# A change to a kernel

A Trainium2 kernel in Tile. Each change is traced through the code before it is run; then its result is given, and at the end why.

## The inputs

The reference program's inputs, by name, type and shape:

~~~text
L0_attn_x: float32 [2, 1024, 128]
L0_attn_Wq: float32 [128, 128]
L0_attn_Wk: float32 [128, 128]
L0_attn_Wv: float32 [128, 128]
L0_attn_Wo: float32 [128, 128]
L0_attn_W_down_kv: float32 [128, 32]
L0_attn_W_up_k: float32 [32, 128]
L0_attn_W_up_v: float32 [32, 128]
L0_ffn_router_w: float32 [160, 128]
L0_ffn_expert_bias: float32 [160]
L0_ffn_w_gate: float32 [160, 64, 128]
L0_ffn_w_down: float32 [160, 128, 64]
L0_ffn_w_gate_shared: float32 [64, 128]
L0_ffn_w_down_shared: float32 [128, 64]
L1_attn_M_init: float32 [128, 128]
L1_attn_eta_w: float32 [128]
L1_attn_eta_b: float32 [1]
L1_attn_alpha_w: float32 [128]
L1_attn_alpha_b: float32 [1]
L1_attn_gate_w: float32 [128]
L1_attn_gate_b: float32 [1]
L1_attn_vg_w1: float32 [128, 128]
L1_attn_vg_w2: float32 [128, 128]
L1_ffn_gate_w: float32 [8, 128]
L1_ffn_w13_weight: float32 [8, 512, 128]
L1_ffn_w2_weight: float32 [8, 128, 256]
~~~

## The kernel

This version passes the check below. Parts that the changes do not touch are left out, as marked.

~~~python
from contextlib import ExitStack
import concourse.bass as bass
import concourse.tile as tile
from concourse import mybir
from concourse.masks import make_identity
from concourse._compat import with_exitstack
F32 = mybir.dt.float32
I32 = mybir.dt.int32
AF = mybir.ActivationFunctionType
ALU = mybir.AluOpType
AX = mybir.AxisListType
PSUM = bass.MemoryType.PSUM
P = 128
B, S = 2, 1024
T = B * S
NT = T // P
NB = T // 512
NH, HD, DL = 16, 8, 32
NG = NH // 4
KT = S // P
CLAMP = 10000.0
DECAY = 0.01 * 0.01
SCALE = 1.0 / (128.0**0.5 + 1e-08)
NE, INTER0 = 160, 64
ROUTED_SCALE = 2.5
SENT = 12
SOME = 96
MORE = 128
PAGES = NE + MORE
FAR = -3.0e38
ONE = 32 * P * PAGES
ROUND = 1.5 * 2.0**23
CH = 64
NCH = S // CH
NE1, INTER1 = 8, 256
EPS = 1e-05
LIMIT = 2000.0
def attention_general(tc, small, xnT, wq_sb, wk_sb, wv_sb, wdn_sb, wuk_sb, wuv_sb, wo_sb,
                      ident, x_sb, ln_stats):
    nc = tc.nc
    with tc.tile_pool(name="gaw", bufs=1) as aw, tc.tile_pool(name="ga2", bufs=2) as a2, \
            tc.tile_pool(name="gps_s", bufs=2, space=PSUM) as ps_s, \
            tc.tile_pool(name="gps_t", bufs=2, space=PSUM) as ps_t, \
            tc.tile_pool(name="gps_o", bufs=1, space=PSUM) as ps_o, \
            tc.tile_pool(name="gps_m", bufs=1, space=PSUM) as ps_m:
        NF = 2 * S - P
        dec = aw.tile([P, NF], F32, tag="dec", name="dec")
        nc.gpsimd.iota(dec, pattern=[[-1, NF]], base=S - P, channel_multiplier=1,
                       allow_small_or_imprecise_dtypes=True)
        nc.scalar.activation(dec, dec, AF.Abs)
        nc.scalar.activation(dec, dec, AF.Exp, scale=-DECAY)
        for b in range(B):
            qT = aw.tile([P, NG, S], F32, tag="qT", name=f"qT_{b}")
            kT = aw.tile([P, NG, S], F32, tag="kT", name=f"kT_{b}")
            vv = aw.tile([P, KT, NG * P], F32, tag="vv", name=f"vv_{b}")
            for blk in range(2):
                cols = slice(b * S + blk * 512, b * S + (blk + 1) * 512)
                own = slice(blk * 512, (blk + 1) * 512)
                for g in range(NG):
                    pq = ps_t.tile([P, 512], F32, tag="t", name="pq")
                    nc.tensor.matmul(pq, wq_sb[:, g, :], xnT[:, cols], start=True, stop=True)
                    nc.scalar.mul(qT[:, g, own], pq, SCALE)
                pkv = ps_m.tile([P, 512], F32, tag="m", name="pkv")
                nc.tensor.matmul(pkv, wk_sb, xnT[:, cols], start=True, stop=False)
                nc.tensor.matmul(pkv, wv_sb, xnT[:, cols], start=False, stop=True)
                kvT = a2.tile([P, 512], F32, tag="kvT", name="kvT")
                nc.vector.tensor_copy(kvT, pkv)
                pl = ps_m.tile([DL, 512], F32, tag="m", name="pl")
                nc.tensor.matmul(pl, wdn_sb, kvT, start=True, stop=True)
                latT = a2.tile([DL, 512], F32, tag="latT", name="latT")
                nc.vector.tensor_copy(latT, pl)
                for g in range(NG):
                    pk = ps_t.tile([P, 512], F32, tag="t", name="pk")
                    nc.tensor.matmul(pk, wuk_sb[:, g, :], latT, start=True, stop=True)
                    nc.vector.tensor_copy(kT[:, g, own], pk)
                for i in range(4):
                    pv = ps_t.tile([P, 512], F32, tag="t", name="pv")
                    nc.tensor.matmul(pv, latT[:, i * P : (i + 1) * P], wuv_sb, start=True, stop=True)
                    nc.scalar.copy(vv[:, 4 * blk + i, :], pv)
            def scores(qt, h, rs):
                g, j = divmod(h, 4)
                rows = slice(32 * j, 32 * j + 32)
                sc = ps_s.tile([P, S], F32, tag="s", name="sc")
# ... lines 84 to 87 left out
                e = a2.tile([P, S], F32, tag="e", name="e", bufs=3)
                nc.vector.tensor_scalar(e, sc, -CLAMP, CLAMP, ALU.max, ALU.min)
                m = small.tile([P, 1], F32, tag="m", name="m")
# ... lines 91 to 93 left out
                nm = small.tile([P, 1], F32, tag="nm", name="nm")
# ... lines 95 to 97 left out
            def turned(e):
                et = a2.tile([P, KT, P], F32, tag="et", name="et", bufs=5)
                for c in range(2):
                    pt = ps_t.tile([P, 4, P], F32, tag="t", name="pt_e")
                    for i in range(4):
                        kt = 4 * c + i
                        nc.tensor.transpose(pt[:, i, :], e[:, kt * P : (kt + 1) * P], ident)
                    nc.scalar.copy(et[:, 4 * c : 4 * c + 4, :], pt)
                return et
            def values(g, o_ps, ets):
                for kt in range(KT):
                    for j in range(4):
                        c = (4 * g + j) * 32
                        nc.tensor.matmul(o_ps[32 * j : 32 * j + 32, g, :], vv[:, kt, c : c + 32],
                                         ets[j][:, kt, :], start=(kt == 0), stop=(kt == KT - 1))
            def projected(qt, o_ps, rs):
                t = b * KT + qt
                ri = small.tile([P, NH], F32, tag="ri", name="ri")
                nc.vector.reciprocal(ri, rs)
                rb = a2.tile([P, NH, 32], F32, tag="rb", name="rb", bufs=1)
                nc.gpsimd.tensor_copy(rb, ri.unsqueeze(2).to_broadcast([P, NH, 32]))
                pr = ps_m.tile([P, NG, P], F32, tag="m", name="pr")
                for g in range(NG):
                    nc.tensor.transpose(pr[:, g, :], rb[:, 4 * g : 4 * g + 4, :], ident)
                r_sb = a2.tile([P, NG, P], F32, tag="r_sb", name="r_sb", bufs=1)
                nc.scalar.copy(r_sb, pr)
                oT = a2.tile([P, NG, P], F32, tag="oT", name="oT")
                nc.vector.tensor_mul(oT, o_ps, r_sb)
                po = ps_m.tile([P, P], F32, tag="m", name="po")
# ... lines 127 to 134 left out
            for n in range(len(todo) + 1):
                if n < len(todo):
                    qt, h = todo[n]
                    if h == 0:
                        state[qt] = (ps_o.tile([P, NG, P], F32, tag="o", name="o_ps"),
                                     small.tile([P, NH], F32, tag="rs", name="rs"), [])
# ... lines 141 to 149 left out
def attention_bounded(tc, small, xnT, wq_sb, wkc, wvc, wo_sb, ident, x_sb, ln_stats,
                      route0, scattered):
    nc = tc.nc
    with tc.tile_pool(name="bw", bufs=1) as bw, tc.tile_pool(name="bk", bufs=1) as bk, \
            tc.tile_pool(name="bv", bufs=2) as bv, tc.tile_pool(name="bq", bufs=3) as bq, \
            tc.tile_pool(name="be", bufs=4) as be, tc.tile_pool(name="bo", bufs=2) as bo, \
            tc.tile_pool(name="ps_a", bufs=2, space=PSUM) as ps_a, \
            tc.tile_pool(name="ps_b", bufs=4, space=PSUM) as ps_b, tc.manual_schedule():
        def btile(shape, name):
            return bw.tile(shape, F32, tag=name, name=name)
# ... lines 160 to 165 left out
        pos = be.tile([P, S], F32, tag="e", name="pos")
        nc.gpsimd.iota(pos, pattern=[[1, S]], base=0, channel_multiplier=0,
                       allow_small_or_imprecise_dtypes=True)
        up = btile([P, S], "up")
        nc.scalar.activation(up, pos, AF.Exp, scale=c_p)
        dn = btile([P, S], "dn")
        nc.scalar.activation(dn, pos, AF.Exp, scale=c_n)
# ... lines 173 to 177 left out
        vvs = [bv.tile([P, KT, NH + 1, 16], F32, tag="vv", name=f"vv{b}") for b in range(B)]
# ... lines 179 to 184 left out
        def pair(name):
            return ps_a.tile([P, 2, 512], F32, tag="a", name=name)
        def keys(b, g):
            kl[b, g] = bk.tile([P, S], F32, tag=f"kl{g}", name=f"kl{b}{g}")
            ku[b, g] = bk.tile([P, S], F32, tag=f"ku{g}", name=f"ku{b}{g}")
# ... lines 190 to 198 left out
            else:
                for blk in range(2):
                    own = slice(blk * 512, (blk + 1) * 512)
                    raw = bq.tile([P, 512], F32, tag="raw", name="kraw", bufs=2)
# ... lines 203 to 205 left out
        def values(b):
            pv = pair("pv")
            for i in range(KT):
                t = b * KT + i
                nc.tensor.matmul(pv[:, i // 4, (i % 4) * P : (i % 4 + 1) * P],
                                 xnT[:, t * P : (t + 1) * P], wvc, start=True, stop=True)
            for h in range(2):
                nc.scalar.copy(vvs[b][:, 4 * h : 4 * h + 4, 0:NH, 0:HD],
                               pv[:, h, :].rearrange("p (a h d) -> p a h d", a=4, d=HD))
        def queries(u):
            b, qb, g = units[u]
            own = slice(qb * 512, (qb + 1) * 512)
            pq = ps_b.tile([P, 512], F32, tag="b", name="pq")
            nc.tensor.matmul(pq, wq_sb[:, g, :], xnT[:, b * S + qb * 512 : b * S + (qb + 1) * 512],
                             start=True, stop=True)
            ql[u] = bq.tile([P, 512], F32, tag="ql", name="ql")
            qu[u] = bq.tile([P, 512], F32, tag="qu", name="qu")
            mp[u] = bq.tile([P, 4, 4, 2], F32, tag="mp", name="mp")
# ... lines 224 to 226 left out
            else:
                raw = bq.tile([P, 512], F32, tag="raw", name="qraw", bufs=2)
# ... lines 229 to 231 left out
        def shift(u):
            pm = ps_b.tile([P, 512], F32, tag="b", name="pm")
            for i in range(4):
                nc.tensor.transpose(pm[:, i * P : (i + 1) * P],
                                    pad[:, i, :, :].rearrange("p a b -> p (a b)"), ident)
            ms = bq.tile([P, 512], F32, tag="raw", name="ms", bufs=2)
            nc.scalar.copy(ms, pm)
            nc.gpsimd.tensor_add(qu[u], qu[u], ms)
            nc.gpsimd.tensor_add(ql[u], ql[u], ms)
# ... lines 241 to 255 left out
        def tile_of(u, k):
            return (4 * units[u][1] + k - FIRST) % KT
        FIRST = 4
        def rows_of(half, j):
            return slice(64 * half + 32 * j, 64 * half + 32 * j + 32)
        def other(u):
# ... lines 262 to 271 left out
            eo[u] = be.tile([P, 4, 512], F32, tag="eo", name="eo", bufs=1)
            for half in range(2):
                nc.scalar.activation(eo[u][:, 2 * half : 2 * half + 2, :], ps[half], AF.Exp)
        def exps(u, k, half):
            b, qb, g = units[u]
            kt = tile_of(u, k)
            if half == 1:
                es[u, k] = be.tile([P, 4, 512], F32, tag="e", name="e")
            e = es[u, k]
            ps = [ps_b.tile([P, 512], F32, tag="b", name="sb") for _ in range(2)]
# ... lines 282 to 289 left out
            def after():
                for j in range(2):
                    nc.scalar.activation(e[:, 2 * half + j, :], ps[j], AF.Exp)
            return todo, after
        def whole(u, k):
            cols = slice((k - FIRST) * P, (k - FIRST + 1) * P)
            nc.vector.copy_predicated(es[u, k][:, :, cols],
                                      upp.bitcast(I32).unsqueeze(1).to_broadcast([P, 4, P]),
                                      eo[u][:, :, cols])
        def both(*work):
            work = [w for w in work if w]
            for n in range(0, max((len(w[0]) for w in work), default=0), 2):
                for w in work:
                    for out, lhs, rhs in w[0][n : n + 2]:
                        nc.tensor.matmul(out, lhs, rhs, start=True, stop=True)
            for w in work:
                w[1]()
        def product(u, k):
# ... lines 308 to 310 left out
            o_ps = ps_b.tile([P, 512], F32, tag="b", name="o_ps")
# ... lines 312 to 316 left out
            if k == 1:
                od[u] = bo.tile([P, 512], F32, tag="od", name="od")
                nc.scalar.copy(od[u], o_ps)
            elif k == 2:
                os[u] = bo.tile([P, 512], F32, tag="o", name="o")
# ... lines 322 to 324 left out
            else:
                part = bo.tile([P, 512], F32, tag="part", name="part", bufs=1)
# ... lines 327 to 330 left out
        def sums(u):
            ps = ps_b.tile([P, 512], F32, tag="b", name="ps_r")[:, 0:16]
            for i in range(4):
                nc.tensor.matmul(ps[:, 4 * i : 4 * i + 4], os[u][:, i * P : (i + 1) * P],
                                 ident[:, HD::32], start=True, stop=True)
            ri = bo.tile([P, 16], F32, tag="ri", name="ri")
            nc.vector.reciprocal(ri, ps)
            ris[u] = bo.tile([P, 16, 32], F32, tag="rb", name="rb", bufs=1)
            nc.gpsimd.tensor_copy(ris[u], ri.unsqueeze(2).to_broadcast([P, 16, 32]))
        def divided(u):
            b, qb, g = units[u]
            pd = ps_b.tile([P, 512], F32, tag="b", name="pd")
            for i in range(4):
                nc.tensor.transpose(pd[:, i * P : (i + 1) * P],
                                    ris[u][:, 4 * i : 4 * i + 4, :].rearrange("p a b -> p (a b)"),
                                    ident)
            oT[g] = os[u]
            if g < NG - 1:
                oT[g] = bo.tile([P, 512], F32, tag=f"oT{g}", name=f"oT{g}", bufs=1)
            nc.vector.tensor_mul(oT[g], os[u], pd)
        def projected(u, po):
            b, qb, g = units[u]
            for i in range(4):
                for k in range(NG):
                    nc.tensor.matmul(po[:, i * P : (i + 1) * P], oT[k][:, i * P : (i + 1) * P],
                                     wo_sb[:, k, :], start=(k == 0), stop=(k == NG - 1))
            t = b * KT + 4 * qb
            nc.vector.tensor_add(x_sb[:, t : t + 4, :], x_sb[:, t : t + 4, :],
                                 po.rearrange("p (a b) -> p a b", a=4))
            for i in range(4):
                ln_stats(t + i)
        LEAD, N, U = 11, 9, len(units)
        when = [1, 2, 3, 4, 5, 6, 7, 8, 9, 10, 11, 12, 13, 14, 15, 16]
        routes = [route0(i, lambda name: ps_b.tile([P, 512], F32, tag="b", name=name))
                  for i in range(NB - 1)]
        sent = [scattered(i, 0, 32 if i < NB - 2 else SENT) for i in range(NB - 1)]
        keys(0, 0)
        queries(0)
        end = N * U
# ... lines 370 to 414 left out
def model(ctx, tc, x, wq, wk, wv, wo, wdown, wupk, wupv, rw, ebias, wg, wd, wgs, wds,
          m0, etaalpha, eta_b, alpha_b, gw, gate_b, vg1, vg2, gw1, w13, w2, out):
    nc = tc.nc
    const = ctx.enter_context(tc.tile_pool(name="const", bufs=1))
    def cst(shape, name):
        return const.tile(shape, F32, tag=name, name=name)
    def load(ap, shape, name):
        w = cst(shape, name)
        nc.sync.dma_start(w, ap)
        return w
# ... lines 425 to 430 left out
    ones = cst([P, P], "ones")
# ... lines 432 to 436 left out
    small = ctx.enter_context(tc.tile_pool(name="small", bufs=4))
    def ln_stats(t):
        st = small.tile([P, 6], F32, tag="st", name=f"st_{t}")
        nc.vector.bn_stats(st, x_sb[:, t, :])
        nc.vector.bn_aggr(mv[:, t, :], st)
    def ln_rstd():
        nc.scalar.activation(rstd, mv[:, :, 1], AF.Sqrt, bias=eps_t)
        nc.vector.reciprocal(rstd, rstd)
    def ln_block(psum, xnT, blk, xn_of):
        pt = psum.tile([P, 4, P], F32, tag="m", name="pt")
        for i in range(4):
            t = 4 * blk + i
            xn = xn_of(t)
            nc.vector.tensor_scalar(xn, x_sb[:, t, :], mv[:, t, 0:1], rstd[:, t : t + 1],
                                    ALU.subtract, ALU.mult)
            nc.tensor.transpose(pt[:, i, :], xn, ident)
        nc.scalar.copy(xnT[:, blk * 512 : (blk + 1) * 512], pt.rearrange("p a b -> p (a b)"))
# ... lines 454 to 456 left out
    fd = ctx.enter_context(tc.tile_pool(name="fd", bufs=1, space=bass.MemoryType.DRAM))
    xs = fd.tile([P * PAGES, P], F32, tag="xs", name="xs")
    ys = fd.tile([P * PAGES, P], F32, tag="ys", name="ys")
    wt = fd.tile([P * NE, P], F32, tag="wt", name="wt")
    l0w = ExitStack()
    rt = l0w.enter_context(tc.tile_pool(name="rt", bufs=1))
    def rtile(shape, name, dtype=F32):
        return rt.tile(shape, dtype, tag=name, name=name)
    U32 = mybir.dt.uint32
    tri = rtile([P, P], "tri")
    nc.gpsimd.memset(tri, float(PAGES))
    nc.gpsimd.affine_select(tri, tri, [[1, P]], ALU.is_ge, 0.0, base=-1, channel_multiplier=-1)
    nc.vector.scalar_tensor_tensor(tri, ident, float(ONE), tri, ALU.mult, ALU.add)
    ahead = rtile([P, P], "ahead")
    nc.gpsimd.memset(ahead, float(PAGES))
    one_e = rtile([P, NE], "one_e")
    nc.gpsimd.memset(one_e, 1.0)
    page = rtile([P, 1], "page")
    nc.gpsimd.iota(page, pattern=[[0, 1]], base=NE, channel_multiplier=1,
                   allow_small_or_imprecise_dtypes=True)
    floor_t = rtile([P, 1], "floor_t")
    nc.gpsimd.memset(floor_t, -0.5 - 0.5 / (P * PAGES))
    rows = rtile([P, NE], "rows")
    nc.gpsimd.memset(rows, 0.0)
    cur = rtile([P, NE], "cur")
    nc.gpsimd.iota(cur, pattern=[[1, NE]], base=1, channel_multiplier=0,
                   allow_small_or_imprecise_dtypes=True)
    at = rtile([P, NE], "at")
    nc.gpsimd.tensor_copy(at, cur)
    given = rtile([P, 1], "given")
    nc.gpsimd.memset(given, float(NE))
    minus = rtile([P, 1], "minus")
    nc.gpsimd.memset(minus, -1.0)
    idx = rtile([P, NT, 8], "idxu", U32)
    ec = rtile([P, NB], "ec")
    xn_ = [rtile([P, 4, P], f"xn0{i}") for i in range(NB - 1)]
    pr_ = [rtile([P, 4, NE], f"pr{i}") for i in range(NB - 1)]
    key_ = [rtile([P, 4, NE], f"key{i}") for i in range(NB - 1)]
    m8_ = [rtile([P, 4, 8], f"m8{i}") for i in range(NB - 1)]
    m8s_ = [rtile([P, 4, 8], f"m8s{i}") for i in range(NB - 1)]
    x0T = rtile([P, 512], "x0T")
    mask = rtile([P, 4, NE], "mask")
    macc = rtile([P, 2, NE], "macc")
    crossed = rtile([P, 4, NE], "crossed")
    small_e = [rtile([P, NE], f"small_e{n}") for n in range(4)]
    small_t = [rtile([P, 4], f"small_t{n}") for n in range(4)]
    between = rtile([1, 1], "between")
    scatters = []
    def route0(i, psum):
        xn, pr, key, m8, m8s = xn_[i], pr_[i], key_[i], m8_[i], m8s_[i]
        t0 = 4 * i
        var, mean = mv[:, t0 : t0 + 4, 1], mv[:, t0 : t0 + 4, 0]
# ... lines 509 to 526 left out
        for j in range(4):
            nc.tensor.transpose(pt[:, j * P : (j + 1) * P], xn[:, j, :], ident)
        nc.scalar.copy(x0T, pt)
        yield
        for h in range(2):
            pl = psum("pl_f")[:, 0 : 2 * NE].rearrange("p (a e) -> p a e", a=2)
            for j in range(2):
                k = 2 * h + j
                nc.tensor.matmul(pl[:, j, :], x0T[:, k * P : (k + 1) * P], rw_sb,
                                 start=True, stop=False)
                nc.tensor.matmul(pl[:, j, :], ones[0:1, :], bias_sb[0:1, :],
                                 start=False, stop=True)
            nc.vector.tensor_scalar(pr[:, 2 * h : 2 * h + 2, :], pl, -80.0, -1.0,
                                    ALU.max, ALU.mult)
            yield
        nc.scalar.activation(pr, pr, AF.Exp)
        nc.scalar.activation(pr, pr, AF.Identity, scale=-1.0, bias=minus)
        yield
        for j in range(4):
            nc.vector.max(m8[:, j, :], pr[:, j, :])
            nc.vector.match_replace(mask[:, j, :], m8[:, j, :], pr[:, j, :], 0.0)
            if j == 1:
                yield
        nc.vector.tensor_scalar(mask, mask, -0.5, None, ALU.is_ge)
        yield
        nc.gpsimd.tensor_add(macc[:, 0, :], mask[:, 0, :], mask[:, 1, :])
        nc.gpsimd.tensor_add(macc[:, 1, :], macc[:, 0, :], mask[:, 2, :])
        yield
        sums = [mask[:, 0, :], macc[:, 0, :], macc[:, 1, :]]
        pn = psum("pn_r")[:, 0:NE]
        nc.tensor.matmul(pn, ones, sums[2], start=True, stop=False)
        nc.tensor.matmul(pn, ones, mask[:, 3, :], start=False, stop=True)
        count_e, more_e, cum, e1 = small_e
        nc.vector.tensor_add(count_e, pn, rows)
        for h in range(2):
            pv = psum("pv_r")[:, 0 : 2 * NE].rearrange("p (a e) -> p a e", a=2)
            for j in range(2):
                k = 2 * h + j
                nc.tensor.matmul(pv[:, j, :], tri, mask[:, k, :], start=True, stop=False)
                if k:
                    nc.tensor.matmul(pv[:, j, :], ahead, sums[k - 1], start=False, stop=False)
                nc.tensor.matmul(pv[:, j, :], ones[0:1, :], at[0:1, :], start=False, stop=True)
            own = slice(2 * h, 2 * h + 2)
            nc.scalar.copy(key[:, own, :], pv)
            nc.scalar.activation(crossed[:, own, :], pv, AF.Identity, scale=1.0 / (P * PAGES),
                                 bias=floor_t)
            yield
        nc.vector.tensor_scalar(more_e, count_e, 1.0 / P, -0.5 - 0.5 / P, ALU.mult, ALU.add)
        nc.vector.tensor_scalar(more_e, more_e, ROUND, -ROUND, ALU.add, ALU.add)
        nc.vector.tensor_scalar(more_e, more_e, 0.0, None, ALU.max)
        nc.vector.tensor_tensor_scan(cum, more_e, more_e, given, ALU.add, ALU.max)
        nc.vector.tensor_sub(e1, cum, cur)
        far = rows
        nc.vector.scalar_tensor_tensor(far, e1, (P * PAGES - 1.0) * 32, more_e,
# ... lines 581 to 591 left out
        for j in range(4):
            nc.vector.max(m8s[:, j, :], key[:, j, :])
        nc.vector.tensor_scalar(idx[:, t0 : t0 + 4, :], m8s, -1.0 - ONE, None, ALU.add)
        nc.vector.scalar_tensor_tensor(rows, more_e, -float(P), count_e, ALU.mult, ALU.add)
        nc.vector.scalar_tensor_tensor(e1, more_e, 1.0, e1, ALU.is_ge, ALU.mult)
        nc.vector.tensor_add(cur, cur, e1)
        nc.vector.scalar_tensor_tensor(at, rows, float(PAGES), cur, ALU.mult, ALU.add)
        nc.vector.tensor_copy(given, cum[:, NE - 1 : NE])
# ... lines 600 to 602 left out
    def scattered(i, first, end):
        for n in range(first, end):
            j, k = divmod(n, 8)
            nc.gpsimd.memset(between, 0.0)
            s = nc.gpsimd.indirect_dma_start(
                xs, bass.IndirectOffsetOnAxis(ap=idx[:, 4 * i + j, k : k + 1], axis=0),
                xn_[i][:, j, :], None).ins
            tc.declare_no_dep(s, group="rows", reason="no row is given out twice")
            tc.add_to_no_dep_group("rows", s)
            scatters.append(s)
            yield
    with tc.tile_pool(name="aw", bufs=1) as aw:
        def aload(ap, shape, name):
            w = aw.tile(shape, F32, tag=name, name=name)
            nc.sync.dma_start(w, ap)
            return w
# ... lines 619 to 626 left out
        bias_sb = load(ebias.partition_broadcast(P), [P, NE], "bias_sb")
# ... lines 628 to 655 left out
        xnT = aw.tile([P, T], F32, tag="xnT", name="xnT")
        wkc = aw.tile([P, NG, P], F32, tag="wkc", name="wkc")
        wvc = aw.tile([P, P], F32, tag="wvc", name="wvc")
        with tc.tile_pool(name="a0", bufs=2) as a0, \
                tc.tile_pool(name="ps_0", bufs=2, space=PSUM) as ps_0:
            wkv = a0.tile([P, P], F32, tag="wkv", name="wkv")
            nc.vector.tensor_add(wkv, wk_sb, wv_sb)
            pw = ps_0.tile([P, P], F32, tag="m", name="pw")
            nc.tensor.transpose(pw, wkv, ident)
            wkvT = a0.tile([P, P], F32, tag="wkvT", name="wkvT")
            nc.vector.tensor_copy(wkvT, pw)
            pw1 = ps_0.tile([DL, P], F32, tag="m", name="pw1")
            nc.tensor.matmul(pw1, wdn_sb, wkvT, start=True, stop=True)
            w1T = a0.tile([DL, P], F32, tag="w1T", name="w1T")
            nc.vector.tensor_copy(w1T, pw1)
            pwk = ps_0.tile([P, NG * P], F32, tag="m", name="pwk")
            nc.tensor.matmul(pwk, w1T, wuk_sb.rearrange("p a b -> p (a b)"), start=True, stop=True)
            nc.vector.tensor_copy(wkc.rearrange("p a b -> p (a b)"), pwk)
            pwv = ps_0.tile([P, P], F32, tag="m", name="pwv")
# ... lines 675 to 677 left out
            sqw = a0.tile([P, NG * P], F32, tag="sqw", name="sqw")
            nn = a0.tile([P, 2, NH], F32, tag="nn", name="nn")
# ... lines 680 to 684 left out
            pn = ps_0.tile([P, 2 * NH], F32, tag="m", name="pn_w")
            nc.tensor.matmul(pn, ones, nn.rearrange("p a b -> p (a b)"), start=True, stop=True)
            n1 = a0.tile([1, 2 * NH], F32, tag="n1", name="n1")
            nc.vector.tensor_copy(n1, pn[0:1, :])
            n2 = a0.tile([1, NH], F32, tag="n2", name="n2")
            nc.vector.tensor_mul(n2, n1[:, 0:NH], n1[:, NH : 2 * NH])
            nc.vector.tensor_scalar(n2, n2, (LIMIT / (SCALE * P)) ** 2, None, ALU.is_lt)
            fl = aw.tile([1, 1], I32, tag="fl", name="fl")
            nc.vector.tensor_reduce(fl, n2, AX.X, ALU.min)
            for blk in range(NB):
                ln_block(ps_0, xnT, blk, lambda t: a0.tile([P, P], F32, tag="xn", name=f"xn_{t}"))
# ... lines 696 to 700 left out
        with cond.Else():
            attention_general(tc, small, xnT, wq_sb, wk_sb, wv_sb, wdn_sb, wuk_sb, wuv_sb, wo_sb,
                              ident, x_sb, ln_stats)
            with tc.tile_pool(name="ps_r", bufs=4, space=PSUM) as ps_r:
                for i in range(NB - 1):
                    for _ in route0(i, lambda name: ps_r.tile([P, 512], F32, tag="r", name=name)):
# ... lines 707 to 709 left out
    with tc.tile_pool(name="fw", bufs=1) as fw, tc.tile_pool(name="fs", bufs=3) as fs, \
            tc.tile_pool(name="ps_g", bufs=4, space=PSUM) as ps_g, \
            tc.tile_pool(name="ps_o", bufs=1, space=PSUM) as ps_o, \
            tc.tile_pool(name="ps_s", bufs=3, space=PSUM) as ps_s:
        def ftile(shape, name):
            return fw.tile(shape, F32, tag=name, name=name)
        def side(shape, name):
            return ps_s.tile(shape, F32, tag="s", name=name)
        cD1 = fd.tile([KT, NE1 * B * P], F32, tag="cD1", name="cD1")
        l0b = ExitStack()
        l0p = l0b.enter_context(tc.tile_pool(name="l0p", bufs=1))
        wg_sb = l0p.tile([P, NE * INTER0], F32, tag="wg_sb", name="wg_sb")
        nq = NE * INTER0 // 4
        wdr = wd.rearrange("(n p) d -> p n d", p=P)
        wd_sb = l0p.tile([P, NE // 2, P], F32, tag="wd_sb", name="wd_sb")
# ... lines 725 to 728 left out
        nc.gpsimd.iota(prow, pattern=[[0, 1]], base=0, channel_multiplier=1,
                       allow_small_or_imprecise_dtypes=True)
# ... lines 731 to 736 left out
        def shared(i):
# ... lines 738 to 741 left out
            xT = fs.tile([P, 512], F32, tag="xsh", name="xsh", bufs=3)
            nc.vector.tensor_copy(xT, pt.rearrange("p a b -> p (a b)"))
            yield
            g_ps = ps_g.tile([INTER0, 512], F32, tag="g", name="gs_ps")
            nc.tensor.matmul(g_ps, wgs_sb, xT, start=True, stop=True)
            hh = fs.tile([INTER0, 512], F32, tag="hsh", name="hsh", bufs=1)
# ... lines 748 to 754 left out
        widx = fw.tile([P, MORE], U32, tag="widx", name="widx")
        count = fw.tile([1, 1], mybir.dt.int32, tag="count", name="count")
        def further():
            e1 = fs.tile([P, 1], F32, tag="e1", name="e1")
            left = fs.tile([P, NB], F32, tag="left", name="left")
            nc.vector.scalar_tensor_tensor(left, ec, NE - 0.5, ec, ALU.is_lt, ALU.mult,
                                           accum_out=e1)
            eb = fs.tile([P, P], F32, tag="eb", name="eb", bufs=1)
            nc.vector.tensor_copy(eb, e1.to_broadcast([P, P]))
            pe = side([P, P], "pe_r")
            nc.tensor.matmul(pe, eb, ident, start=True, stop=True)
            nc.vector.tensor_scalar(widx, pe, float(P), prow, ALU.mult, ALU.add)
            nc.vector.tensor_scalar(count, given[0:1, :], -float(NE), None, ALU.add)
        def weights():
            for i in range(NB):
                key, pr, m8, m8s = key_[i], pr_[i], m8_[i], m8s_[i]
                sm = fs.tile([P, 4], F32, tag="sm", name="sm")
                nc.vector.reciprocal(m8, m8)
                nc.vector.tensor_reduce(sm, m8, AX.X, ALU.add, negate=True)
                nc.vector.tensor_scalar(sm, sm, 1e-09, None, ALU.add)
                nc.vector.reciprocal(sm, sm)
                junk = fs.tile([P, NE], F32, tag="junk", name="junk", bufs=1)
                for j in range(4):
                    own = w8[:, 4 * i + j, :]
                    for k in range(8):
                        nc.vector.scalar_tensor_tensor(junk, key[:, j, :], m8s[:, j, k : k + 1],
                                                       pr[:, j, :], ALU.is_equal, ALU.mult,
                                                       accum_out=own[:, k : k + 1])
# ... lines 783 to 787 left out
        GP = 8
        xg, hg, wx_g = {}, {}, {}
        def fetched(n):
            xp = p3.tile([P, GP, P], F32, tag="xp", name="xp")
            ld = nc.sync.dma_start(xp, xsr[:, n * GP : (n + 1) * GP, :]).ins
            for s in scatters:
                tc.add_manual_dep(ld, s.name, mybir.DependencyInfo(mybir.DependencyClass.Sync,
# ... lines 795 to 797 left out
            if n * GP >= NE:
                wx = p3.tile([P, GP, P], F32, tag="wx", name="wx")
# ... lines 800 to 805 left out
        def turned(n):
            xp = xg[n]
            xT = p2.tile([P, GP, P], F32, tag="xT", name="xT")
            for h in range(2):
                pt = side([P, 4, P], "pt_x")
                for q in range(4):
                    nc.tensor.transpose(pt[:, q, :], xp[:, 4 * h + q, :], ident)
                if h:
                    nc.vector.tensor_copy(xT[:, 4:8, :], pt)
                else:
                    nc.scalar.copy(xT[:, 0:4, :], pt)
            xg[n] = xT
        def opened(n):
            xT = xg.pop(n)
            if n in wx_g:
                hg[n] = p2.tile([P, GP, P], F32, tag="hx", name="hx")
                for h in range(2):
                    g_ps = ps_g.tile([P, 4, P], F32, tag="g", name="gx_ps")
                    for q in range(4):
                        for s in range(2):
                            nc.tensor.matmul(g_ps[64 * s : 64 * s + 64, q, :],
                                             wx_g[n][:, 4 * h + q, 0:INTER0], xT[:, 4 * h + q, :],
                                             start=True, stop=True)
                    nc.scalar.activation(hg[n][:, 4 * h : 4 * h + 4, :], g_ps, AF.Silu)
                return
            g_ps = ps_g.tile([P, GP // 2, P], F32, tag="g", name="g_ps")
            for m in range(GP // 2):
                for s in range(2):
                    e = n * GP + 2 * m + s
                    nc.tensor.matmul(g_ps[64 * s : 64 * s + 64, m, :],
                                     wg_sb[:, e * INTER0 : (e + 1) * INTER0],
                                     xT[:, 2 * m + s, :], start=True, stop=True)
            hg[n] = p2.tile([P, GP // 2, P], F32, tag="hg", name="hg")
            nc.scalar.activation(hg[n], g_ps, AF.Silu)
        def closed(n):
            h = hg.pop(n)
            y = p2.tile([P, GP, P], F32, tag="y", name="y")
            y_ps = [ps_g.tile([P, 512], F32, tag="g", name="y_ps") for _ in range(2)]
# ... lines 844 to 862 left out
            nc.sync.dma_start(ysr[:, n * GP : (n + 1) * GP, :], y)
        def pages(groups, beside):
            for n in range(-2, len(groups) + 2):
                for ahead, step in ((2, fetched), (0, turned), (-1, opened), (-2, closed)):
                    if 0 <= n + ahead < len(groups):
                        step(groups[n + ahead])
                for _ in range(4):
                    next(beside, None)
# ... lines 871 to 893 left out
        def of_pair(a, p):
            return a.rearrange("p (b k) c -> p b k c", b=B)[:, :, p, :]
        def roots(p):
            rt = fs.tile([P, 2, B], F32, tag="rt", name="rt")
            nc.scalar.activation(rt[:, 0, :], of_pair(mv, p)[:, :, 1], AF.Sqrt, bias=eps_t)
            nc.scalar.activation(rt[:, 1, :], of_pair(mv, p)[:, :, 1], AF.Sqrt, scale=float(P))
            return rt
        def normal(p, rt, name):
            r = fs.tile([P, B], F32, tag="rp", name="rp")
            nc.vector.reciprocal(r, rt[:, 0, :])
            nm = fs.tile([P, B], F32, tag="nmr", name="nmr")
            nc.vector.scalar_tensor_tensor(nm, of_pair(mv, p)[:, :, 0], -1.0, r, ALU.mult, ALU.mult)
            xn = f2.tile([P, B, P], F32, tag=name, name=name)
            for b in range(B):
                nc.scalar.activation(xn[:, b, :], x_sb[:, b * KT + p, :], AF.Identity,
                                     scale=r[:, b : b + 1], bias=nm[:, b : b + 1])
            return xn, r
        def turned_pair(xn, name):
            pt = side([P, B, P], "pt")
            for b in range(B):
                nc.tensor.transpose(pt[:, b, :], xn[:, b, :], ident)
            xT = f2.tile([P, B, P], F32, tag=name, name=name, bufs=3)
            nc.scalar.copy(xT, pt)
            return xT
        ready, made, x2T, xcs = {}, {}, {}, {}
        def prepared(p):
# ... lines 920 to 924 left out
            kn = fs.tile([P, B], F32, tag="kn", name="kn")
# ... lines 926 to 935 left out
            sg = fs.tile([P, B, 2], F32, tag="sg", name="sg")
# ... lines 937 to 942 left out
            km = fs.tile([P, B, 2], F32, tag="km", name="km")
            nc.vector.tensor_copy(km, pk[:, :, 0:2])
            dm = fs.tile([P, B, 2], F32, tag="dm", name="dm")
# ... lines 946 to 950 left out
            gate = fs.tile([P, B, 2], F32, tag="gate", name="gate")
# ... lines 952 to 957 left out
            am = fs.tile([P, B, 2], F32, tag="am", name="am")
            bk = fs.tile([P, B, 2], F32, tag="bk", name="bk")
# ... lines 960 to 966 left out
        def memory(p):
            xnT, am, bk, dm = ready.pop(p)
            outT = f2.tile([P, B, P], F32, tag="outT", name="outT")
            siT = f2.tile([P, B, P], F32, tag="siT", name="siT")
            made[p] = outT, siT
            for c in range(2):
# ... lines 973 to 979 left out
                for b in range(B if not last else 0):
                    kept.append(f2.tile([P, P], F32, tag=f"kp{b}", name="kp"))
# ... lines 982 to 985 left out
                hs = fs.tile([P, B], F32, tag="hs", name="hs")
# ... lines 987 to 998 left out
                ss = fs.tile([P, B], F32, tag="ss", name="ss")
                news = []
                for b in range(B):
                    new = f2.tile([P, P], F32, tag=f"new{b}", name="new")
                    nc.vector.scalar_tensor_tensor(new, pe[:, b, :], bk[:, b, c : c + 1], kept[b],
                                                   ALU.mult, ALU.add)
                    sq = f2.tile([P, P], F32, tag="sq", name="sq_n")
# ... lines 1006 to 1010 left out
                nr = fs.tile([P, B], F32, tag="nr", name="nr")
# ... lines 1012 to 1018 left out
        def finished(p):
# ... lines 1020 to 1039 left out
            l8 = fs.tile([P, B, NE1], F32, tag="l8", name="l8")
            chosen = fs.tile([P, B, NE1], F32, tag="chosen", name="chosen")
            both = fs.tile([P, B], F32, tag="both", name="both")
# ... lines 1043 to 1045 left out
            pr = fs.tile([P, B, NE1], F32, tag="pr1", name="pr_g")
# ... lines 1047 to 1058 left out
            cT = f2.tile([NE1, B * P], F32, tag="cT2", name="cT2")
            nc.scalar.mul(cT, pc.rearrange("p a b -> p (a b)"), 0.5)
            nc.sync.dma_start(cD1[p].rearrange("(e t) -> e t", e=NE1), cT)
            cs = f2.tile([P, NE1, B * P], F32, tag="cb1", name="cb1")
# ... lines 1063 to 1065 left out
        def experts1(p):
            cs, xT = xcs.pop(p), x2T.pop(p).rearrange("p a b -> p (a b)")
            o_ps = ps_o.tile([P, 512], F32, tag="o", name="og_ps")[:, : B * P]
            xc, hw = {}, {}
            def weighted(e):
                xc[e] = f3.tile([P, B * P], F32, tag="xc", name="xc")
                nc.vector.tensor_mul(xc[e], xT, cs[:, e, :])
            def product(ps, e, part, rhs):
                for h in range(2):
                    at = (4 * e + 2 * part + h) * P
                    nc.tensor.matmul(ps[:, h, :], w13_sb[:, at : at + P], rhs, start=True, stop=True)
            def closed(e):
                for h in range(2):
                    nc.tensor.matmul(o_ps, w2_sb[:, 2 * e + h, :], hw[e][:, h, :],
                                     start=(e == h == 0), stop=(e == NE1 - 1 and h == 1))
            weighted(0)
            weighted(1)
            for e in range(NE1):
                g_ps = ps_g.tile([P, 2, B * P], F32, tag="g", name="gg_ps")
                product(g_ps, e, 0, xT)
                hh = f3.tile([P, 2, B * P], F32, tag="hh", name="hh_g")
                nc.scalar.activation(hh, g_ps, AF.Silu)
                yield
                u_ps = ps_g.tile([P, 2, B * P], F32, tag="g", name="u_ps")
# ... lines 1090 to 1092 left out
                hw[e] = f3.tile([P, 2, B * P], F32, tag="hw", name="hw_g")
# ... lines 1094 to 1098 left out
            o_sb = f2.tile([P, B, P], F32, tag="o_sb", name="o_sb")
# ... lines 1100 to 1109 left out
        def gathered():
            late = []
            def add(t, k, gt):
                nc.vector.scalar_tensor_tensor(x_sb[:, t, :], gt, w8[:, t, k : k + 1],
                                               x_sb[:, t, :], ALU.mult, ALU.add)
                if k == 7:
                    ln_stats(t)
            for p in range(KT):
                for t in (p, KT + p):
                    for k in range(8):
                        gt = f3.tile([P, P], F32, tag="gt", name="gt", bufs=24)
# ... lines 1121 to 1126 left out
            for a in late:
                add(*a)
                yield
        def steps(g, n=1):
            for _ in range(n):
                next(g, None)
        w = weights()
        with tc.manual_schedule():
            last = route0(NB - 1, lambda name: ps_g.tile([P, 512], F32, tag="g", name=name))
            behind = scattered(NB - 2, SENT, 32)
            beside = [shared(i) for i in range(NB)]
            steps(last)
            steps(behind, 32)
            steps(beside[0])
            steps(last, 3)
            steps(last, 2)
            steps(beside[1])
            steps(last)
            steps(last, 2)
            steps(beside[2])
            for _ in last:
                pass
            for _ in scattered(NB - 1, 0, 32):
                pass
            further()
            for i in range(NB):
                for _ in beside[i]:
                    pass
            steps(w, 96)
# ... lines 1156 to 1158 left out
        with tc.tile_pool(name="p2", bufs=2) as p2, tc.tile_pool(name="p3", bufs=3) as p3:
# ... lines 1160 to 1172 left out
        f1 = layer1.enter_context(tc.tile_pool(name="f1", bufs=1))
        f2 = layer1.enter_context(tc.tile_pool(name="f2", bufs=2))
        f3 = layer1.enter_context(tc.tile_pool(name="f3", bufs=3))
        w13_sb = f1.tile([P, NE1 * 2 * INTER1], F32, tag="w13_sb", name="w13_sb")
        w2_sb = f1.tile([P, NE1 * 2, P], F32, tag="w2_sb", name="w2_sb")
# ... lines 1178 to 1220 left out
    def heads(w):
        n = w.shape[0]
        padded = np.zeros((n, NH, 32), w.dtype)
        padded[:, :, :HD] = w.reshape(n, NH, HD)
        return padded.reshape(n, NG, P)
# ... lines 1226 to 1253 left out
def kernel(**inputs):
# ... lines 1255 to 1259 left out
    for name, a in _laid_out(np, {k: np.asarray(v) for k, v in inputs.items()}).items():
        a = np.ascontiguousarray(a)
        arrays[f"in_{name}"] = a
        args.append(nc.dram_tensor(f"in_{name}", a.shape, mybir.dt.from_np(a.dtype),
                                   kind="ExternalInput").ap())
    args.append(nc.dram_tensor("out_x", (T, P), F32, kind="ExternalOutput").ap())
# ... lines 1266 to 1270 left out
~~~

## The check

Each version is built for the chip and then run in the instruction-level simulator with its race detector on. The run must end, and the outputs must be finite and agree with the reference within bounds. A version can fail by a data race, a semaphore race, a deadlock, NaN or inf, wrong values, a read of memory that it has not written, or a refusal by the build. The simulator fills memory that was never written with NaN and refuses most reads of bytes that still belong to an earlier tile. Tile gives a tile its slot at its first write; tiles of one tag take their slots in the order in which the code first writes them, while other ready work may be reordered; a deadlock over slots is found when the kernel is built.

## Change 1, to the kernel above

~~~diff
--- before.py
+++ after.py
@@ -6,6 +6,7 @@
 from concourse._compat import with_exitstack
 F32 = mybir.dt.float32
 I32 = mybir.dt.int32
+BF16 = mybir.dt.bfloat16
 AF = mybir.ActivationFunctionType
 ALU = mybir.AluOpType
 AX = mybir.AxisListType
@@ -23,7 +24,7 @@
 SCALE = 1.0 / (128.0**0.5 + 1e-08)
 NE, INTER0 = 160, 64
 ROUTED_SCALE = 2.5
-SENT = 12
+SENT = 13
 SOME = 96
 MORE = 128
 PAGES = NE + MORE
@@ -360,7 +361,7 @@
             for i in range(4):
                 ln_stats(t + i)
         LEAD, N, U = 11, 9, len(units)
-        when = [1, 2, 3, 4, 5, 6, 7, 8, 9, 10, 11, 12, 13, 14, 15, 16]
+        when = [1, 2, 3, 4, 5, 6, 7, 8, 9, 10, 11, 12, 13, 14, 15]
         routes = [route0(i, lambda name: ps_b.tile([P, 512], F32, tag="b", name=name))
                   for i in range(NB - 1)]
         sent = [scattered(i, 0, 32 if i < NB - 2 else SENT) for i in range(NB - 1)]
@@ -463,26 +464,32 @@
     def rtile(shape, name, dtype=F32):
         return rt.tile(shape, dtype, tag=name, name=name)
     U32 = mybir.dt.uint32
-    tri = rtile([P, P], "tri")
+    tri = rtile([P, P], "tri", BF16)
     nc.gpsimd.memset(tri, float(PAGES))
     nc.gpsimd.affine_select(tri, tri, [[1, P]], ALU.is_ge, 0.0, base=-1, channel_multiplier=-1)
     nc.vector.scalar_tensor_tensor(tri, ident, float(ONE), tri, ALU.mult, ALU.add)
-    ahead = rtile([P, P], "ahead")
-    nc.gpsimd.memset(ahead, float(PAGES))
+    consts = []
+    for n, value in enumerate((1.0, float(PAGES), PAGES / P, 1.0 / P)):
+        consts.append(rtile([P, P], f"const{n}", BF16))
+        nc.gpsimd.memset(consts[n], value)
+    ones_h, ahead, of_rows, of_cur = consts
+    mid = rtile([P, 1], "mid")
+    nc.gpsimd.memset(mid, float(P))
     one_e = rtile([P, NE], "one_e")
     nc.gpsimd.memset(one_e, 1.0)
     page = rtile([P, 1], "page")
     nc.gpsimd.iota(page, pattern=[[0, 1]], base=NE, channel_multiplier=1,
                    allow_small_or_imprecise_dtypes=True)
     floor_t = rtile([P, 1], "floor_t")
-    nc.gpsimd.memset(floor_t, -0.5 - 0.5 / (P * PAGES))
+    nc.gpsimd.memset(floor_t, 1.0 / PAGES - 0.5 - 0.5 / (P * PAGES))
     rows = rtile([P, NE], "rows")
     nc.gpsimd.memset(rows, 0.0)
     cur = rtile([P, NE], "cur")
     nc.gpsimd.iota(cur, pattern=[[1, NE]], base=1, channel_multiplier=0,
                    allow_small_or_imprecise_dtypes=True)
-    at = rtile([P, NE], "at")
-    nc.gpsimd.tensor_copy(at, cur)
+    state = rtile([P, 2, NE], "state", BF16)
+    nc.gpsimd.memset(state[:, 0, :], 0.0)
+    nc.gpsimd.tensor_scalar(state[:, 1, :], cur, -float(P), None, ALU.add)
     given = rtile([P, 1], "given")
     nc.gpsimd.memset(given, float(NE))
     minus = rtile([P, 1], "minus")
@@ -496,7 +503,7 @@
     m8s_ = [rtile([P, 4, 8], f"m8s{i}") for i in range(NB - 1)]
     x0T = rtile([P, 512], "x0T")
     mask = rtile([P, 4, NE], "mask")
-    macc = rtile([P, 2, NE], "macc")
+    chosen = rtile([P, 4, NE], "chosen", BF16)
     crossed = rtile([P, 4, NE], "crossed")
     small_e = [rtile([P, NE], f"small_e{n}") for n in range(4)]
     small_t = [rtile([P, 4], f"small_t{n}") for n in range(4)]
@@ -533,13 +540,11 @@
             for j in range(2):
                 k = 2 * h + j
                 nc.tensor.matmul(pl[:, j, :], x0T[:, k * P : (k + 1) * P], rw_sb,
-                                 start=True, stop=False)
-                nc.tensor.matmul(pl[:, j, :], ones[0:1, :], bias_sb[0:1, :],
-                                 start=False, stop=True)
-            nc.vector.tensor_scalar(pr[:, 2 * h : 2 * h + 2, :], pl, -80.0, -1.0,
-                                    ALU.max, ALU.mult)
-            yield
-        nc.scalar.activation(pr, pr, AF.Exp)
+                                 start=True, stop=True)
+            nc.vector.tensor_add(pr[:, 2 * h : 2 * h + 2, :], pl,
+                                 bias_sb.unsqueeze(1).to_broadcast([P, 2, NE]))
+            yield
+        nc.scalar.activation(pr, pr, AF.Exp, scale=-1.0)
         nc.scalar.activation(pr, pr, AF.Identity, scale=-1.0, bias=minus)
         yield
         for j in range(4):
@@ -547,27 +552,23 @@
             nc.vector.match_replace(mask[:, j, :], m8[:, j, :], pr[:, j, :], 0.0)
             if j == 1:
                 yield
-        nc.vector.tensor_scalar(mask, mask, -0.5, None, ALU.is_ge)
+        nc.vector.tensor_scalar(chosen, mask, -0.5, None, ALU.is_ge)
         yield
-        nc.gpsimd.tensor_add(macc[:, 0, :], mask[:, 0, :], mask[:, 1, :])
-        nc.gpsimd.tensor_add(macc[:, 1, :], macc[:, 0, :], mask[:, 2, :])
-        yield
-        sums = [mask[:, 0, :], macc[:, 0, :], macc[:, 1, :]]
         pn = psum("pn_r")[:, 0:NE]
-        nc.tensor.matmul(pn, ones, sums[2], start=True, stop=False)
-        nc.tensor.matmul(pn, ones, mask[:, 3, :], start=False, stop=True)
+        for j in range(4):
+            nc.tensor.matmul(pn, ones_h, chosen[:, j, :], start=(j == 0), stop=(j == 3))
         count_e, more_e, cum, e1 = small_e
         nc.vector.tensor_add(count_e, pn, rows)
         for h in range(2):
             pv = psum("pv_r")[:, 0 : 2 * NE].rearrange("p (a e) -> p a e", a=2)
-            for j in range(2):
-                k = 2 * h + j
-                nc.tensor.matmul(pv[:, j, :], tri, mask[:, k, :], start=True, stop=False)
-                if k:
-                    nc.tensor.matmul(pv[:, j, :], ahead, sums[k - 1], start=False, stop=False)
-                nc.tensor.matmul(pv[:, j, :], ones[0:1, :], at[0:1, :], start=False, stop=True)
             own = slice(2 * h, 2 * h + 2)
-            nc.scalar.copy(key[:, own, :], pv)
+            nc.tensor.matmul(pv, tri, chosen[:, own, :], start=True, stop=False)
+            for lhs, a in ([(of_rows, state[:, 0, :]), (of_cur, state[:, 1, :])]
+                           + [(ahead, chosen[:, j, :]) for j in range(2 * h)]):
+                nc.tensor.matmul(pv, lhs, a.unsqueeze(1).to_broadcast([P, 2, NE]),
+                                 start=False, stop=False)
+            nc.tensor.matmul(pv[:, 1, :], ahead, chosen[:, 2 * h, :], start=False, stop=True)
+            nc.scalar.activation(key[:, own, :], pv, AF.Identity, bias=mid)
             nc.scalar.activation(crossed[:, own, :], pv, AF.Identity, scale=1.0 / (P * PAGES),
                                  bias=floor_t)
             yield
@@ -595,7 +596,8 @@
         nc.vector.scalar_tensor_tensor(rows, more_e, -float(P), count_e, ALU.mult, ALU.add)
         nc.vector.scalar_tensor_tensor(e1, more_e, 1.0, e1, ALU.is_ge, ALU.mult)
         nc.vector.tensor_add(cur, cur, e1)
-        nc.vector.scalar_tensor_tensor(at, rows, float(PAGES), cur, ALU.mult, ALU.add)
+        nc.vector.tensor_copy(state[:, 0, :], rows)
+        nc.vector.tensor_scalar(state[:, 1, :], cur, -float(P), None, ALU.add)
         nc.vector.tensor_copy(given, cum[:, NE - 1 : NE])
         nc.vector.scalar_tensor_tensor(e1, cum, page, one_e, ALU.is_le, ALU.mult,
                                        accum_out=ec[:, i : i + 1])
@@ -770,6 +772,7 @@
                 key, pr, m8, m8s = key_[i], pr_[i], m8_[i], m8s_[i]
                 sm = fs.tile([P, 4], F32, tag="sm", name="sm")
                 nc.vector.reciprocal(m8, m8)
+                nc.vector.tensor_scalar(pr, pr, -FAR, None, ALU.max)
                 nc.vector.tensor_reduce(sm, m8, AX.X, ALU.add, negate=True)
                 nc.vector.tensor_scalar(sm, sm, 1e-09, None, ALU.add)
                 nc.vector.reciprocal(sm, sm)
@@ -822,10 +825,9 @@
                 for h in range(2):
                     g_ps = ps_g.tile([P, 4, P], F32, tag="g", name="gx_ps")
                     for q in range(4):
-                        for s in range(2):
-                            nc.tensor.matmul(g_ps[64 * s : 64 * s + 64, q, :],
-                                             wx_g[n][:, 4 * h + q, 0:INTER0], xT[:, 4 * h + q, :],
-                                             start=True, stop=True)
+                        twice = wx_g[n][:, 4 * h + q, 0:INTER0].unsqueeze(1)
+                        nc.tensor.matmul(g_ps[:, q, :], twice.to_broadcast([P, 2, INTER0]),
+                                         xT[:, 4 * h + q, :], start=True, stop=True)
                     nc.scalar.activation(hg[n][:, 4 * h : 4 * h + 4, :], g_ps, AF.Silu)
                 return
             g_ps = ps_g.tile([P, GP // 2, P], F32, tag="g", name="g_ps")
@@ -1140,10 +1142,9 @@
             steps(beside[0])
             steps(last, 3)
             steps(last, 2)
+            steps(last)
             steps(beside[1])
-            steps(last)
             steps(last, 2)
-            steps(beside[2])
             for _ in last:
                 pass
             for _ in scattered(NB - 1, 0, 32):
~~~

### Trace

**1. Hunks, in the diff's order.**
- `BF16` is defined.
- `SENT` goes from 12 to 13. It splits the scatters of block `NB - 2` between `sent` and `behind`.
- `when` loses its last entry (16 to 15).
- `tri` becomes bf16. `ahead` and three other constants (`ones_h`, `of_rows`, `of_cur`) become bf16 tiles `const0` to `const3`. `mid` is new, and `floor_t` gains `1.0 / PAGES`.
- `at` is replaced by `state`, [P, 2, NE] bf16.
- `macc` is dropped, and `chosen`, [P, 4, NE] bf16, is added.
- In `route0` the bias matmul becomes a `tensor_add`. The -80 clamp goes, and `Exp` takes `scale=-1.0`.
- The counting and key matmuls are regrouped, and `key` adds `mid`.
- The end of the route writes `state`.
- `weights` gains `tensor_scalar(pr, pr, -FAR, None, ALU.max)`.
- `opened` uses one 128-column matmul with a broadcast stationary operand.
- The final schedule moves `steps(last)` and drops `steps(beside[2])`.

**2. `SENT` and `when`.** NB = 2048 / 512 = 4, so `sent[2]` covers n = 0..12 and `behind = scattered(2, 13, 32)` covers 13..31, which is 19 scatters. `steps(behind, 32)` drains all of them and `next(g, None)` tolerates the surplus. No scatter is lost or doubled. The removed `macc` block carried one `yield`, which matches the one entry taken from `when`. The loop that consumes `when` is left out.

**3. Are the bf16 constants exact?** PAGES = 288 = 1.125 x 256. ONE = 32 x 128 x 288 = 288 x 4096. 288/128 = 2.25, and 1/128 is a power of two. All fit in eight significant bits. `affine_select` keeps j - p - 1 >= 0, so the diagonal is 0 before `ident * ONE` is added and becomes exactly ONE. All three writers of `tri` precede any matmul, and the four constants are each filled by their own memset. Exact.

**4. Is `state` exact in bf16?** `more_e` rounds count/128 - 0.5 - 0.5/128. Count 128 gives 0.496, so 0; count 129 gives 0.504, so 1. Then `rows = count_e - 128 * more_e` stays in 0..128. `cur` runs from 1 to at most 288, so `cur - 128` lies in -127..160. Integers up to 256 are exact, so both rows hold. The first values come from a memset and `nc.gpsimd.tensor_scalar(state[:, 1, :], cur, -float(P), ...)`, both on SBUF, which GpSimd may access. Later values are copied after `rows` and `cur` are rewritten, so the alias `far = rows` does not leak into them.

**5. Does `pv` still mean the same?** `of_rows` sums 128 equal partitions: 128 x 2.25 x rows = 288 x rows. `of_cur` gives cur - 128. So `pv` is the old value minus 128, and `bias=mid` (128) restores it for `key`. For `crossed`, the missing 128/(P*PAGES) = 1/288 is what `floor_t` gained. Sums stay below 2^24. The rounding margin is 0.5/36864 = 1.4e-5, against an error near 2e-6 at magnitude 32. Equal.

**6. PSUM grouping of `pv`.** The output is 2 x 160 fp32 = 1280 bytes, inside one 2 KiB bank. For h = 0: `tri` on tokens 0, 1 with `start=True`, the two state products on both halves, then `ahead` x chosen 0 on half 1. For h = 1: `ahead` x chosen 0 and 1 on both halves, then chosen 2 on half 1. These are the old prefix sums. Half 0 never sees `stop=True`. The Trainium skill's PSUM page says that setting `last_mm` has no observable effect, and only one start opens this bank, so the bits of both halves are set before the adds. `pn` accumulates j = 0..3 with one start. Sound.

**7. The logits.** `pr` used to be -max(z, -80), followed by exp. Now `pr` is z, and `Exp` with scale -1 gives the same for z above -80. The `tensor_add` has one PSUM input (`pl`) and one SBUF input, so the rule of at most one PSUM tensor input is kept. `bias_sb` is loaded with `partition_broadcast(P)`, so every partition is written, not just row 0. Below about -88 the exponential can now overflow; then `pr` is -inf, and a later 0 x -inf would be NaN. Whether the data goes there cannot be seen. The new line in `weights` appears meant for that.

**8. `chosen` and the names.** `tensor_scalar(chosen, mask, -0.5, None, ALU.is_ge)` writes all [P, 4, NE] before any matmul. The `chosen` in `finished` and the `ahead` in `pages` are locals of those functions. The `state` in `attention_general` belongs to another function. No clash among printed lines.

**9. The new line in `weights`.** What sign does `pr` have there? `nc.scalar.activation(pr, pr, AF.Identity, scale=-1.0, bias=minus)` gives -exp(-z) - 1, at most -1. The mask confirms it: chosen entries are replaced by 0.0 and recognised by `>= -0.5`. And `FAR = -3.0e38`, so `-FAR` is +3.0e38. The added instruction is therefore max(pr, +3.0e38).

First trip, i = 0: with z = 0, pr = -2 becomes 3.0e38. An entry at -inf becomes the same number, and so do all 4 x 160 columns of every partition. Middle and last trips, i = 2 and i = 3, do the same to their own `pr`.

**10. Does anything consume the flattened `pr`?** Yes: `scalar_tensor_tensor(junk, key[:, j, :], m8s[:, j, k : k + 1], pr[:, j, :], ALU.is_equal, ALU.mult, accum_out=own[:, k : k + 1])`. Its accumulator should pick the chosen expert's -(1 + exp(-z)). It now picks 3.0e38 for every slot, with 159 zeros added. The keys differ per expert through `cur`, so one match is expected and the sum stays finite. Meanwhile `sm` comes from `m8`, taken before the clamp, and stays right.

Lines 783 to 787 are left out. A reciprocal of `own`, as for `m8`, would give about 3e-39, a weight near zero. No later step could restore the lost per-expert values in `own`. `add` then does `gt * w8 + x_sb`, so the routed part is wrong for every token.

**11. `opened`.** `twice` is [P, 2, 64] with a zero step, giving 128 stationary columns, and the output `g_ps[:, q, :]` covers 128 partitions. Rows 0..63 and 64..127 get the same product as the two old matmuls. The repeat is an element step along the partition, which the operand form has room for. Fine.

**12. Schedule.** `last` gets 1, 3, 2, 1, 2 steps as before and is then drained; `beside[2]` starts later, in the loop `for i in range(NB)`. `xsh` has three slots and only two are taken early, so fewer tiles are held than before. The rest of `shared` is left out; nothing printed forms a cycle.

**13. Weighing.** Build-side risks (the broadcast stationary operand, mixed dtypes) look legal. Infinity from the dropped clamp depends on data. The fault met on every schedule is step 9: all router scores become +3.0e38, a finite number, so the expert weights lose their values. The forecast is finite but wrong output; a non-finite result through the unseen lines is the lesser possibility.

Verdict before the run: it gives wrong values (chance of passing: 3 in 100).

### Result

The version was refused by the build.

~~~text
AssertionError: matmul: the stationary operand (lhsT) lowers to [[1024, 128], [0, 2], [1, 64]], which must be a [K, M] pattern with exactly one free dimension (got 3 dims including the partition dim); slice or rearrange lhsT so its free dims merge (the compiler back end: "RHS AP can only have one free dimension")
  line 1268, in kernel: model(tc, *args)
  line 1167, in model: pages(mixed, w)
  line 870, in pages: step(groups[n + ahead])
  line 829, in opened: nc.tensor.matmul(g_ps[:, q, :], twice.to_broadcast([P, 2, INTER0]),
~~~

## Trying a fix

The message concerns `lhsT` of the matmul in `opened`, which step 11 of the trace called fine. `wx_g[n][:, 4 * h + q, 0:INTER0]` has a partition step of GP * P = 1024 elements over 128 partitions. `unsqueeze(1)` and `to_broadcast([P, 2, INTER0])` add `[0, 2]` before `[1, 64]`. A step of 0 cannot merge with that run, so two free dimensions remain where one is allowed. The change's `twice` lines set this off. The repair can give each matmul the 64-column run alone and still fill both halves of `g_ps`; the two earlier matmuls do so without another SBUF tile. The other printed broadcasts in matmuls are moving operands. Separately, the values fault of step 9 remains: `-FAR` is +3.0e38, so the clamp must use `FAR`.

~~~diff
--- before.py
+++ after.py
@@ -773,5 +773,5 @@
                 sm = fs.tile([P, 4], F32, tag="sm", name="sm")
                 nc.vector.reciprocal(m8, m8)
-                nc.vector.tensor_scalar(pr, pr, -FAR, None, ALU.max)
+                nc.vector.tensor_scalar(pr, pr, FAR, None, ALU.max)
                 nc.vector.tensor_reduce(sm, m8, AX.X, ALU.add, negate=True)
                 nc.vector.tensor_scalar(sm, sm, 1e-09, None, ALU.add)
@@ -826,7 +826,8 @@
                     g_ps = ps_g.tile([P, 4, P], F32, tag="g", name="gx_ps")
                     for q in range(4):
-                        twice = wx_g[n][:, 4 * h + q, 0:INTER0].unsqueeze(1)
-                        nc.tensor.matmul(g_ps[:, q, :], twice.to_broadcast([P, 2, INTER0]),
-                                         xT[:, 4 * h + q, :], start=True, stop=True)
+                        for s in range(2):
+                            nc.tensor.matmul(g_ps[64 * s : 64 * s + 64, q, :],
+                                             wx_g[n][:, 4 * h + q, 0:INTER0], xT[:, 4 * h + q, :],
+                                             start=True, stop=True)
                     nc.scalar.activation(hg[n][:, 4 * h : 4 * h + 4, :], g_ps, AF.Silu)
                 return
~~~

Each stationary operand is again one run of 64 columns, in the form that passed before, and no tile is added. `FAR` turns only values below -3.0e38, minus infinity included, into a finite number and leaves ordinary scores alone. The remaining risk is in what the refusal hid: the regrouped `pv` sums, whose half 0 has no `stop=True`, the bf16 routing operands, and the later start of `beside[2]`. The trace's arithmetic supports the sums, so a pass is likely. Chance of passing: 82 in 100.

The patched version passed the check.

The run confirms that the build takes the two 64-column matmuls and that the whole version passes; the patched version was not run on a chip. The patch cures the refusal but gives up the change's single matmul per `q`. Copying the repeated columns into a contiguous tile first could keep it, at the cost of that tile. The `FAR` line was never run alone, so its hunk rests on the trace's arithmetic.

## Why change 1 failed

The rule that decides the case comes from the build's message: the free dims of a stationary operand must merge into one. Two merge only when the outer step equals the inner extent times the inner step, and a repeat with step 0 in front of a longer run never meets that. Before the change, each matmul in this branch took the plain slice `wx_g[n][:, 4 * h + q, 0:INTER0]`, and the repeat lay in the output rows, `g_ps[64 * s : 64 * s + 64, q, :]`.

On a chip. The build refuses this version, so no program exists and nothing reaches a chip.

The trace in hindsight. Step 11 went wrong. It saw the right operand, "[P, 2, 64] with a zero step, giving 128 stationary columns", and closed it with "an element step along the partition, which the operand form has room for". That holds for an operand's encoding in general; it was not tested for the stationary side of a matmul. Step 13 repeated it with "look legal". The printed code gave a warning: the stationary operands of the other printed matmuls are plain slices or views whose free dims merge, while the other new broadcast in a matmul, `a.unsqueeze(1).to_broadcast([P, 2, NE])`, is a moving operand.

Steps 9 and 10 hold by the printed arithmetic, and the patched version puts `FAR`, a floor, in place of `-FAR`. The wrong values forecast from them were never run: a build refusal comes before any value, so they could not decide this result, although step 13 called them met on every schedule.

To carry over. When a change broadcasts or reshapes the stationary operand of a matmul, write out its [step, count] pairs and check that the free dims merge into one; a zero-step repeat in front of a unit-step run does not.
